# A change to a kernel

A Trainium2 kernel in raw Bass. Each change is traced through the code before it is run; then its result is given, and at the end why.

## The inputs

The reference program's inputs, by name, type and shape:

~~~text
L0_attn_representations: float32 [2, 1024, 128]
L0_attn_Wc: float32 [1280, 128]
L0_attn_bc: float32 [1280]
L0_attn_Wo: float32 [128, 1024]
L0_attn_bo: float32 [128]
L0_ffn_Wg: float32 [8, 128]
L0_ffn_W1: float32 [8, 256, 128]
L0_ffn_W2: float32 [8, 256, 128]
L0_ffn_W3: float32 [8, 128, 256]
L1_attn_a_params: float32 [64]
L1_attn_B_w: float32 [128, 128]
L1_attn_C_w: float32 [128, 128]
L1_attn_D: float32 [128]
L1_ffn_gate_w: float32 [8, 128]
L1_ffn_expert_bias: float32 [8]
L1_ffn_w1: float32 [8, 128, 352]
L1_ffn_w2: float32 [8, 352, 128]
L1_ffn_w3: float32 [8, 128, 352]
L2_attn_Wqkv: float32 [384, 128]
L2_attn_Wproj: float32 [128, 128]
L2_attn_bproj: float32 [128]
L2_ffn_tile_sigs: float32 [8, 32]
L2_ffn_W: float32 [8, 128, 128]
L2_ffn_b: float32 [8, 128]
L3_attn_weight_q: float32 [128, 128]
L3_attn_weight_k: float32 [128, 128]
L3_attn_weight_v: float32 [128, 128]
L3_attn_theta: float32 [128]
L3_ffn_Wg: float32 [128, 8]
L3_ffn_bg: float32 [8]
L3_ffn_W1: float32 [8, 128, 512]
L3_ffn_b1: float32 [8, 512]
L3_ffn_W2: float32 [8, 512, 128]
L3_ffn_b2: float32 [8, 128]
~~~

## The kernel

This version passes the check below. Parts that the changes do not touch are left out, as marked.

~~~python
from contextlib import ExitStack
import numpy as np
import concourse.bass as bass
from concourse import mybir
ALU = mybir.AluOpType
ACT = mybir.ActivationFunctionType
AX = mybir.AxisListType
F32 = mybir.dt.float32
BF16 = mybir.dt.bfloat16
U32 = mybir.dt.uint32
T = 2048
NT = T // 128
NC = 4
CW = 512
NE = 8
EPS = 1e-5
# ... lines 17 to 29 stand in the diff
                  ("wg3", 8), ("th", 1), ("asc", 1), ("dcol", 1), ("bp", 1), ("eb", 8), ("bg", 8),
# ... lines 31 to 41 left out
EARLY = (1, 2, 4, 6, 8, 9)
SCHED = [(g, pr, hf, kt) for g in range(NQ) for pr in range(2) for hf in range(2) for kt in range(8)]
# ... lines 44 to 50 stand in the diff
NG = len(GROUPS)
COPIES = [1 if layer == 3 else 2 for layer, _ in GROUPS]
NTG = [(n * 1024 + NE * (TILE - 1)) // TILE for n in COPIES]
FIRST = [sum(NTG[:q]) for q in range(NG + 1)]
# ... lines 55 to 59 left out
LANES_A = [
# ... lines 61 to 67 left out
    [(78, "gather", 0)],
# ... lines 69 to 75 stand in the diff
    [(71, "end2", 0), (0, "ln", 3, 0)],
# ... lines 77 to 106 left out
    def then_inc(self, *_):
        return self
# ... lines 109 to 111 left out
    def wait_ge(self, sem, value):
        if self.e is not None and self.past.get(id(sem), 0) < value:
            self.e.wait_ge(sem, value)
            self.past[id(sem)] = value
    def mm(self, o, l, r, start=True, stop=True):
        return self.e.matmul(o, l, r, start=start, stop=stop) if self.e else Nothing()
    def tr(self, o, i, idn):
        return self.e.transpose(o, i, idn) if self.e else Nothing()
    def tt(self, o, a, b, op):
        return self.e.tensor_tensor(o, a, b, op) if self.e else Nothing()
    def ts(self, o, a, s0, s1, op0, op1=None):
        if not self.e:
            return Nothing()
        return self.e.tensor_scalar(o, a, s0, None, op0) if op1 is None else self.e.tensor_scalar(o, a, s0, s1, op0, op1)
    def stt(self, o, a, s, b, op0, op1):
        return self.e.scalar_tensor_tensor(out=o, in0=a, scalar=s, in1=b, op0=op0, op1=op1) if self.e else Nothing()
    def red(self, o, a, op, negate=False):
        if not self.e:
            return Nothing()
        return self.e.tensor_reduce(o, a, AX.X, op, negate=True) if negate else self.e.tensor_reduce(o, a, AX.X, op)
    def cp(self, o, a):
        return self.e.tensor_copy(o, a) if self.e else Nothing()
    def rec(self, o, a):
        return self.e.reciprocal(o, a) if self.e else Nothing()
# ... lines 136 to 139 left out
    def scan(self, o, a, b, init, op0, op1):
        return self.e.tensor_tensor_scan(o, a, b, init, op0, op1) if self.e else Nothing()
    def memset(self, o, v):
        return self.e.memset(o, v) if self.e else Nothing()
    def acp(self, o, a):
        return self.e.copy(o, a) if self.e else Nothing()
    def af(self, o, a, fn, **kw):
        return self.e.activation(o, a, fn, **kw) if self.e else Nothing()
    def dma(self, o, i):
        return self.e.dma_start(o, i) if self.e else Nothing()
# ... lines 150 to 160 left out
        e8 = nc.values_load(index, engines=[mybir.EngineType.SP], min_val=0, max_val=NE - 1,
                            skip_runtime_bounds_check_because="the number is held to the last expert where it is made")
# ... lines 163 to 165 left out
        self.new, self.sems, self.place, self.bank = sem, {}, {}, {}
# ... lines 167 to 176 left out
    def up(self, *keys, by=1):
        name = keys[0][0]
        self.n[name] = self.n.get(name, 0) + by
        self.named(name, self.n[name], [k for k in keys if len(k) > 1])
        return self.sem(name), by
    def landed(self, *keys):
        return self.up(*keys, by=16)
    def at(self, *key):
        name, n = self.place.get(key, ("none", 0))
        return self.sem(name), n
    def last(self, name):
        return self.sem(name), self.n.get(name, 0)
    def take(self, ring):
        i = self.turn.get(ring, 0)
        self.turn[ring] = i + 1
        return ring[i % len(ring)]
    def vacant(self, b):
        return self.sem(f"bank{b}_empty"), self.n.get(f"bank{b}_full", 0)
    def filled(self, b, *keys):
        name = f"bank{b}_full"
        self.n[name] = self.n.get(name, 0) + 1
        self.named(name, self.n[name], keys)
        for k in keys:
            self.bank[k] = b
        return self.sem(name), 1
    def emptied(self, key, *keys):
        name, n = self.place[key]
        self.named(name.replace("full", "empty"), n, keys)
        return self.sem(name.replace("full", "empty")), 1
# ... lines 206 to 216 left out
        for _ in range(n if isinstance(n, int) else n[args[0]]):
# ... lines 218 to 232 left out
def _program(nc, A, out, ctx):
# ... lines 234 to 238 left out
    up, landed, at, last = marks.up, marks.landed, marks.at, marks.last
    take, vacant, filled, emptied, bank = marks.take, marks.vacant, marks.filled, marks.emptied, marks.bank
    ps = ctx.enter_context(nc.psum_tensor("ps", [128, 8, CW], F32))
    cf = sb("cf", [128, CF_KEPT])
    cb = sb("cb", [128, CB_N], BF16)
    xs = sb("xs", [128, NT, 128])
    xnT = sb("xnT", [128, T])
    gT = sb("gT", [128, T])
# ... lines 247 to 249 left out
    def C(name):
        o, n = CF_COLS[name]
# ... lines 252 to 258 stand in the diff
    def v3(ap, k):
        return ap.rearrange("p (t k) -> p t k", k=k)
    def bc8(ap):
        return ap.unsqueeze(2).to_broadcast([128, ap.shape[1], 8])
    SM = [0]
    def sm(n):
# ... lines 265 to 270 left out
    gs, g1, g3, oh1, oh2 = (sm(128) for _ in range(5))
    spread0 = sm(64).bitcast(BF16)
    r1, r2, r3, mn_, mt_ = sm(16), sm(16), sm(16), sm(32), sm(32)
# ... lines 274 to 290 left out
    psum_sb = sb("psum_sb", [128, 2048])
# ... lines 292 to 298 left out
    wA = sb("wA", [128, 1280 + 1024])
# ... lines 300 to 303 left out
    bv, bvr = psum_sb[:, 0:1024], psum_sb[:, 1024:2048]
# ... lines 305 to 308 left out
    xsort = [nc.dram_tensor(f"xsort{h}", [NTG[0] * TILE, 128], F32).ap() for h in range(2)]
    ysort = [nc.dram_tensor(f"ysort{h}", [NTG[0] * TILE, 128], F32).ap() for h in range(2)]
    rt = sb("rt", [128, 768])
# ... lines 312 to 315 left out
    pr1 = [area(20400 + 2048 * k, 2048) for k in range(2)]
    pr2 = [area(24496 + 2048 * k, 2048) for k in range(2)]
    pe_sb = pr2[0][0:32, 0:1024]
    qkv = [area(28592 + 384 * k, 384) for k in range(2)]
    sc2 = [area(29360 + 256 * k, 256) for k in range(2)]
    st2 = [area(29872 + 64 * k, 64) for k in range(2)]
    gTT2 = osb_[:, 0:512].bitcast(BF16)
# ... lines 323 to 338 left out
    def M(name):
        o_, n_ = MISC_COLS[name]
        return wA[:, o_:o_ + n_]
    def lnbuf(layer, c):
# ... lines 343 to 352 stand in the diff
    gate3 = [rt[:, 681 + 8 * h:689 + 8 * h] for h in range(2)]
    gap0 = [rt[:, 697 + 8 * h:705 + 8 * h] for h in range(2)]
# ... lines 355 to 372 left out
    def buf(name, J):
        ring = (early if J < FIRST[2] else late)[name]
        return ring[J % len(ring)]
    def weights(J):
        return w_early[J % NW0] if J < FIRST[2] else w_late[(J - FIRST[2]) % NW]
    def w_in(J):
        return f"wa_in{J % NW0}" if J < FIRST[2] else f"w_in{(J - FIRST[2]) % NW}"
    def cols(c):
        return slice(CW * c, CW * c + CW)
# ... lines 382 to 385 left out
    def xtiles(c):
        return xs[:, 4 * c:4 * c + 4, :]
# ... lines 388 to 392 left out
        g, pr, hf, _ = SCHED[8 * u]
        return g, hf, pr, 1024 * (g // 4) + 512 * hf
    def searched(i):
        done = min(i + sum(j < i for j in EARLY), 16 * (NBL - 1))
# ... lines 397 to 402 left out
    def feed_forward(moe, groups):
        slot = 0
        for q in groups:
            while slot < START[q]:
                slot += 1
                yield
# ... lines 409 to 422 stand in the diff
            buf = lnbuf(layer, c)
            b = take(ring[0])
            pe.wait_ge(*vacant(b))
# ... lines 426 to 589 left out
        def tables():
            for k, (l, r) in enumerate(((M("bw"), C("ft")), (M("bw"), C("jft")), (C("fi"), M("cw")),
                                        (C("fij"), M("cw")))):
# ... lines 593 to 598 stand in the diff
            pe.wait_ge(*vacant(b))
            pe.mm(ps[:, b, 0:1], C("sm")[0:64, :], M("asc")[0:64, :]).then_inc(*filled(b, ("omega", 0)))
        def rec(c):
            x_ = xnT[:, cols(c)]
            pe.wait_ge(*at("xn", 1, c))
            pe.wait_ge(*at("mat_sb", 3))
            for k, w_ in enumerate((wt, wjt)):
                b = take(ring[0])
                pe.wait_ge(*vacant(b))
                pe.mm(ps[:, b, :], w_, x_).then_inc(*filled(b, ("bu", c, k)))
                yield
            yield
            yield
            b = take(ring[0])
            pe.wait_ge(*vacant(b))
            pe.wait_ge(*at("rec_dve", c, "states"))
            pe.mm(ps[:, b, :], gt_, bb_[c % 2], stop=False)
            pe.mm(ps[:, b, :], gjt, bj_[c % 2], start=False).then_inc(*filled(b, ("y1", c)))
        def position():
# ... lines 618 to 624 left out
            ins.then_inc(*filled(b, ("pscore", 0)))
            yield
            split_transposes(8, 0, ("pos",))
        def ffn2(c):
# ... lines 629 to 639 stand in the diff
                if e8 >= 1:
                    p = e8 - 1
# ... lines 642 to 650 left out
            ins.then_inc(*filled(5, ("ffn", 2, c)))
        def tile(i):
            k = i % 2
            b = take(ring[0])
            pe.wait_ge(*vacant(b))
            pe.wait_ge(*at("xn", 2, i // 4))
            pe.mm(ps[:, b, 0:384], xnT[:, 128 * i:128 * i + 128], wA[:, 0:384]).then_inc(*filled(b, ("qkv", i)))
            for _ in range(5):
                yield
            b = take(ring[0])
            pe.wait_ge(*vacant(b))
            pe.wait_ge(*at(f"tile{k}_pool", i, "out"))
            pe.tr(ps[:, b, 0:128], ot2[k], ident).then_inc(*filled(b, ("tileT", i)))
# ... lines 664 to 701 left out
        def route(q):
            layer, h = GROUPS[q]
            n = 8 * COPIES[q]
            b = take(ring[0])
            pe.wait_ge(*vacant(b))
            pe.wait_ge(*(at("wg0_in", 0) if layer == 0 else at("misc_in", 0)))
            pe.wait_ge(*at("xn", layer, 2 * h))
            pe.wait_ge(*at("xn", layer, 2 * h + 1))
            for j in range(8):
                i0 = 1024 * h + 128 * j
# ... lines 712 to 726 stand in the diff
                b = take(ring[0])
                pe.wait_ge(*vacant(b))
                pe.wait_ge(*at(f"xsort_in{J % 3}", J))
                x_ = buf("xin", J)
# ... lines 731 to 741 left out
            def up(J, part):
                b = 2 * part if layer == 1 else 2 * (J % 2) + part
                pe.wait_ge(*vacant(b))
                pe.wait_ge(*at("xT_sb", J))
                pe.wait_ge(*at(w_in(J), J))
                for f in range(3 if layer == 1 else 2):
                    o = 384 * part + 128 * f if layer == 1 else 256 * part + 128 * f
                    ins = pe.mm(ps[:, b + f // 2, TILE * (f % 2):TILE * (f % 2) + TILE], weights(J)[:, o:o + 128],
                                buf("xT", J))
# ... lines 751 to 762 stand in the diff
                if j >= 2:
# ... lines 764 to 772 left out
                yield
# ... lines 774 to 780 stand in the diff
                  "ffn2": ffn2, "tile": tile, "att3": att3, "end3": end3, "route": route}
# ... lines 782 to 784 left out
    def vector_program(dve):
        def ln(layer, c):
# ... lines 787 to 955 left out
            dve.tt(xtiles(c), xtiles(c), v3(ps[:, bank["delta", layer, c], :], 128), ALU.add).then_inc(
                *emptied(("delta", layer, c), ("x", layer + 1, c)))
        def end0(c):
# ... lines 959 to 963 left out
            if not under_attention(1, c):
                dve.wait_ge(*at(t, c, "leaky"))
                dve.tt(a, a, xnT[:, cols(c)], ALU.add).then_inc(*up((t,), ("end0", c, "joined")))
# ... lines 967 to 983 stand in the diff
            dve.wait_ge(*at("proj2", c))
            dve.wait_ge(*at("ffn_act", 2, c))
            if c > 0:
                dve.wait_ge(*at("delta", 2, c - 1))
# ... lines 988 to 1111 left out
        def tile(i):
            k = i % 2
            t = f"tile{k}_dve"
            s, mx, ls = sc2[k], st2[k][:, 0:16], st2[k][:, 16:32]
# ... lines 1116 to 1124 stand in the diff
            dve.wait_ge(*at(t, i, "scores"))
            dve.red(mx, s3_, ALU.max, negate=True).then_inc(*up((t, i, "max")))
# ... lines 1127 to 1143 left out
        def att3(c):
# ... lines 1145 to 1158 left out
            for jb in range(nb):
# ... lines 1160 to 1167 left out
                dve.tt(scb[jb % 4][:, i0:512], ps[:, bank["sc3", c, jb], i0:512], dt_sb[:, d0:d0 + 512 - i0],
# ... lines 1169 to 1262 stand in the diff
                n = 512 if layer == 0 else 768
                dve.wait_ge(*at("silu", J))
                dve.wait_ge(*at("hidden_ps", J, 1))
                if J >= 2:
                    dve.wait_ge(*at("yT", J - 2))
                dve.tt(buf("hid", J)[:, 0:n], buf("sil", J)[:, 0:n], two_banks(bank["hidden_ps", J, 1], n),
                       ALU.mult).then_inc(*emptied(("hidden_ps", J, 1), ("hid_dve", J)))
            def y_out(J):
# ... lines 1271 to 1277 stand in the diff
                    dve.wait_ge(*at(f"ysort_out{J % 2}", J - 2))
                src = ps[:, bank["yrow", J], 0:TILE]
# ... lines 1280 to 1326 left out
    def scalar_program(act):
# ... lines 1328 to 1429 left out
        def tile(i):
            k, c = i % 2, i // 4
# ... lines 1432 to 1438 stand in the diff
            act.af(sc2[k], sc2[k], ACT.Exp, scale=0.125).then_inc(*up(("tile_act", i, "exp")))
            for _ in range(3):
# ... lines 1441 to 1450 left out
        def att3(c):
# ... lines 1452 to 1463 left out
            act.wait_ge(*(at("x", 2, 2 + c) if c < 2 else at("delta", 3, c - 2)))
# ... lines 1465 to 1488 stand in the diff
                    else:
                        act.wait_ge(*at("recip_in1", 31))
                        act.wait_ge(*at("sum", 31))
                    act.af(scaled1[h][:, 1024 * k + 128 * i:1024 * k + 128 * i + 128],
                           lnbuf(1, 2 * h + i // 4)[:, 128 * (i % 4):128 * (i % 4) + 128], ACT.Copy,
                           scale=gate1[h][:, 8 * k + i:8 * k + i + 1]).then_inc(*up(("scaled_rows", q, k, i)))
                yield
        def moe(q):
            layer, nt, J0 = GROUPS[q][0], NTG[q], FIRST[q]
# ... lines 1498 to 1534 left out
        def gather(q):
            layer, h = GROUPS[q]
            for k in range(2):
# ... lines 1538 to 1545 left out
                elif layer == 1:
                    act.wait_ge(*at("rows_sum", 1, c))
                    act.af(gT[:, cols(c)], gT[:, cols(c)], ACT.Silu).then_inc(*up(("gather_act",), ("ffn_rows", 1, c)))
                else:
# ... lines 1550 to 1556 stand in the diff
        def feed():
            yield from feed_forward(moe, range(2, NG))
# ... lines 1559 to 1568 left out
    def pool_program(pool):
# ... lines 1570 to 1649 left out
        def end0(c):
# ... lines 1651 to 1655 left out
            pool.tt(a, a, xnT[:, cols(c)], ALU.add).then_inc(*up(("end0_pool",), ("end0", c, "joined")))
        def tile(i):
            k = i % 2
            t = f"tile{k}_pool"
# ... lines 1660 to 1677 stand in the diff
            pool.tt(s3_, s3_, mx.unsqueeze(2).to_broadcast([128, 16, 16]), ALU.add).then_inc(*up((t, i, "shifted")))
# ... lines 1679 to 1685 left out
            yield
# ... lines 1687 to 1697 stand in the diff
                for J in range(FIRST[q - 1] - 3, FIRST[q - 1]):
                    pool.wait_ge(*at(f"xsort_in{J % 3}", J))
            parts = scatters(q)
            for part in parts:
                for k, i in part:
                    if layer == 1:
                        pool.wait_ge(*at("scaled_rows", q, k, i))
                        src = scaled1[h][:, 1024 * k + 128 * i:1024 * k + 128 * i + 128]
                    else:
                        pool.wait_ge(*at("xnT", layer, 2 * h + i // 4))
                        src = lnbuf(layer, 2 * h + i // 4)[:, 128 * (i % 4):128 * (i % 4) + 128]
# ... lines 1709 to 1737 left out
        weave(feed(), LANES_C, {"ln": ln, "tile": tile, "route": route, "gather": gather})
    def sync_program(sp):
        def load_x(c):
# ... lines 1741 to 1750 stand in the diff
                k4 = (2 * (2 * b + 1) + ty) % 4
                sp.wait_ge(*at(f"scr_out{(2 * 2 * b + ty) % 4}", 2 * b, ty))
                sp.wait_ge(*at(f"scr_out{k4}", 2 * b + 1, ty))
# ... lines 1754 to 1784 left out
        def max0():
            stack(0, range(4))
            for _ in range(19):
                yield
# ... lines 1789 to 1805 stand in the diff
        def unit_tail(u, k):
# ... lines 1807 to 1809 left out
            rec = rec_sb[:, 512 * m:512 * m + 512]
# ... lines 1811 to 1869 left out
        def load_rows(J, q):
# ... lines 1871 to 1873 left out
            sp.dma(v3(buf("xin", J), 128), xsort[GROUPS[q][1]][r:r + TILE, :].rearrange("(k p) d -> p k d", p=128)
                   ).then_inc(*landed((f"xsort_in{J % 3}", J)))
# ... lines 1876 to 1882 stand in the diff
            for J in range(FIRST[q], FIRST[q] + 3):
                load_rows(J, q)
        def moe(q):
            nt, J0 = NTG[q], FIRST[q]
# ... lines 1887 to 1935 left out
def constants():
    f = np.zeros((128, CF_N), np.float64)
    def put(name, a):
        o, _ = CF_COLS[name]
# ... lines 1940 to 1946 left out
    J = np.zeros((128, 128))
# ... lines 1948 to 1960 left out
    S = np.concatenate([s, s], 1)
# ... lines 1962 to 1971 left out
    put("seg16", np.tile((np.arange(128) % 16 > 0).astype(np.float64), (128, 1)))
    put("seg8", np.tile((np.arange(64) % 8 > 0).astype(np.float64), (128, 1)))
    put("steps", np.tile(256.0 * np.arange(4), (128, 1)))
    put("tiles", np.tile(1.0 * np.arange(15), (128, 1)))
    put("w8", np.tile(8.0 - np.arange(8), (128, 1)))
    one = 0x3F80
    b = np.zeros((128, CB_N), np.uint16)
# ... lines 1979 to 1987 stand in the diff
        return np.ascontiguousarray(w.reshape(-1, k, w.shape[-1]).transpose(1, 0, 2).reshape(k, -1))
# ... lines 1989 to 2015 left out
             "bg": np.tile(a["L3_ffn_bg"], (128, 1)), "sig": a["L2_ffn_tile_sigs"].T,
# ... lines 2017 to 2036 left out
~~~

## The check

Each version is built for the chip and then run in the instruction-level simulator with its race detector on. The run must end, and the outputs must be finite and agree with the reference within bounds. A version can fail by a data race, a semaphore race, a deadlock, NaN or inf, wrong values, a read of memory that it has not written, or a refusal by the build. The simulator fills memory that was never written with NaN and refuses most reads of bytes that still belong to an earlier tile.

## Change 1, to the kernel above

~~~diff
--- before.py
+++ after.py
@@ -17,13 +17,15 @@
 BIG = -3.0e38
 CF_COLS = {}
 _off = 0
-for _name, _n in (("ident", 128), ("ft", 128), ("jft", 128), ("fi", 128), ("fij", 128), ("sm", 128),
-                  ("w8", 8), ("seg16", 128), ("seg8", 64), ("steps", 4), ("tiles", 15), ("pe", 1024), ("dt", 1024)):
+for _name, _n in (("ident", 128), ("w8", 8), ("seg16", 128), ("seg8", 64), ("steps", 4), ("tiles", 15), ("ft", 128),
+                  ("jft", 128), ("fi", 128), ("fij", 128), ("sm", 128), ("pe", 1024), ("dt", 1024)):
     CF_COLS[_name] = (_off, _n)
     _off += _n
 CF_N = _off
 CF_KEPT = CF_COLS["pe"][0]
-CB_N = 128 + NE * 128 + 256
+CF_EARLY = CF_COLS["ft"][0]
+CB_EARLY = 384
+CB_N = CB_EARLY + NE * 128
 MISC_COLS = {}
 _off = 0
 for _name, _n in (("wqkvp", 512), ("wq", 128), ("wk", 128), ("wv", 128), ("bw", 128), ("cw", 128), ("wg1", 8),
@@ -44,7 +46,7 @@
 NBL = 2 * NQ
 STEPS = {"ln": 3, "qk": 7, "v": 2, "max0": 20, "end0": 3, "tables": 14, "rec": 5,
          "bias": 1, "bias0": 1, "position": 3, "end1": 2, "ffn2": 9, "tile": 6, "end2": 2, "l3start": 2, "att3": (8, 12, 8, 12),
-         "end3": 3, "route": (10, 10, 30, 10, 8, 8), "gather": 2, "first": 1,
+         "end3": 3, "route": (7, 7, 34, 8, 6, 7), "gather": 2, "first": 1,
          "tail0": 4}
 TILE = 256
 GROUPS = ((0, 0), (0, 1), (1, 0), (1, 1), (3, 0), (3, 1))
@@ -69,7 +71,7 @@
 ]
 LANES_B = [
     [(134, "slowly", 2, "end0", 0), (0, "slowly", 2, "ln", 1, 0), (0, "slowly", 2, "end0", 1),
-     (0, "slowly", 2, "ln", 1, 1), (0, "route", 2), (0, "first", 2)],
+     (0, "slowly", 2, "ln", 1, 1), (0, "slowly", 2, "route", 2), (0, "first", 2)],
     [(0, "gather", 1)],
 ]
 LANES_C = [
@@ -252,7 +254,7 @@
         return cf[:, o:o + n]
     ident = C("ident")
     identb = cb[:, 0:128]
-    below, onesb = (cb[:, CB_N - 256 + 128 * i:CB_N - 128 + 128 * i] for i in range(2))
+    below, onesb = (cb[:, 128 + 128 * i:256 + 128 * i] for i in range(2))
     def area(off, n):
         assert off + n <= AR, (off, n)
         return ar[:, off:off + n]
@@ -343,10 +345,9 @@
         if layer == 3:
             return rec_sb[:, 512:1024] if c % 2 == 0 else lrow[:, :]
         return rec_sb[:, 0:512] if layer == 2 else acc_sb[:, CW * c:CW * c + CW]
-    ohs, ins_ = (rt[:, 64 * i:64 * i + 64].bitcast(BF16) for i in range(2))
-    Rs, cmps = rt[:, 128:256], rt[:, 256:288]
-    cs, cums, bases, ejs, sls = rt[:, 288:296], rt[:, 296:304], rt[:, 304:312], rt[:, 312:327], rt[:, 327:343]
-    cmts = rt[:, 343:463]
+    ohs = rt[:, 0:64].bitcast(BF16)
+    Rs = rt[:, 128:256]
+    cums, bases = rt[:, 296:304], rt[:, 304:312]
     experts = [rt[:, 463 + 15 * q:478 + 15 * q].bitcast(U32) for q in range(NG)]
     slots = [rt[:, 553 + 16 * q:569 + 16 * q].bitcast(U32) for q in range(NG)]
     gate1 = [rt[:, 649 + 16 * h:665 + 16 * h] for h in range(2)]
@@ -409,14 +410,14 @@
             for _ in moe(q):
                 slot += 1
                 yield
-    def spread(q, n):
-        return range(n if q == 2 else 0)
+    def choice_steps(q):
+        return (2, 2, 14, 3, 1, 2)[q]
     def scatters(q):
         every = [(k, i) for k in range(COPIES[q]) for i in range(8)]
         n = 1 if q == 2 else 4
         return [every[i:i + n] for i in range(0, len(every), n)]
     def tensor_program(pe):
-        ring = [(5, 6, 7)]
+        ring = [(4, 5, 6, 7)]
         def ln(layer, c):
             for _ in range(2):
                 yield
@@ -593,6 +594,7 @@
                 b = take(ring[0])
                 pe.wait_ge(*vacant(b))
                 pe.wait_ge(*at("misc_in", 0))
+                pe.wait_ge(*at("const2_in", 1))
                 pe.mm(ps[:, b, 0:128], l, r).then_inc(*filled(b, ("mat", k)))
                 yield
             b = take(ring[0])
@@ -629,11 +631,12 @@
             x_ = slice(CW * (c % 2), CW * (c % 2) + CW)
             pe.wait_ge(*at("xn", 2, c))
             pe.wait_ge(*at("gT", "pos"))
+            pe.wait_ge(*at("const2_in", 1))
             for e8 in range(NE + 1):
                 if e8 < NE:
                     b = take(ring[0])
                     pe.wait_ge(*vacant(b))
-                    pe.mm(ps[:, b, :], cb[0:24, 128 + 128 * e8:256 + 128 * e8], gTT2[0:24, x_]).then_inc(
+                    pe.mm(ps[:, b, :], cb[0:24, CB_EARLY + 128 * e8:CB_EARLY + 128 + 128 * e8], gTT2[0:24, x_]).then_inc(
                         *filled(b, ("spread", c, e8)))
                 if e8 == 1:
                     pe.wait_ge(*vacant(5))
@@ -712,15 +715,13 @@
                 ins = pe.mm(ps[:, b, 8 * j:8 * j + 8], xnT[:, i0:i0 + 128],
                             (wg0, M("wg1"), None, M("wg3"))[layer])
             ins.then_inc(*filled(b, ("gscore", q)))
-            for _ in range(4):
-                yield
-            yield from spread(q, 5)
+            for _ in range(choice_steps(q)):
+                yield
             b = take(ring[0])
             pe.wait_ge(*vacant(b))
-            pe.wait_ge(*at("route_dve", q, "counted"))
-            pe.mm(ps[:, b, 0:8 * n], below, ohs[:, 0:8 * n], stop=False)
-            pe.mm(ps[:, b, 0:8 * n], onesb, ins_[:, 0:8 * n], start=False)
-            pe.mm(ps[:, b, 8 * n:8 * n + 8], onesb, ins_[:, n - 1:8 * n:n]).then_inc(*filled(b, ("ranks", q)))
+            pe.wait_ge(*(at("route_dve", q, "chosen") if q != 2 else at("route_pool", q, "chosen")))
+            pe.mm(ps[:, b, 0:8 * n], below, ohs[:, 0:8 * n])
+            pe.mm(ps[:, b, 128:128 + 8 * n], onesb, ohs[:, 0:8 * n]).then_inc(*filled(b, ("ranks", q)))
         def moe(q):
             layer, nt = GROUPS[q][0], NTG[q]
             def x_turned(J):
@@ -751,12 +752,13 @@
                 ins.then_inc(*filled(b, ("hidden_ps", J, part)))
             def down(J):
                 n, o = ((2, 512), (3, 768), None, (4, 512))[layer]
-                pe.wait_ge(*vacant(4))
+                b = take(ring[0])
+                pe.wait_ge(*vacant(b))
                 pe.wait_ge(*at("hid_act" if layer == 3 else "hid_dve", J))
                 for f in range(n):
-                    ins = pe.mm(ps[:, 4, 0:TILE], weights(J)[:, o + 128 * f:o + 128 * f + 128],
+                    ins = pe.mm(ps[:, b, 0:TILE], weights(J)[:, o + 128 * f:o + 128 * f + 128],
                                 buf("hid", J)[:, TILE * f:TILE * f + TILE], start=f == 0, stop=f == n - 1)
-                ins.then_inc(*filled(4, ("yT", J)))
+                ins.then_inc(*filled(b, ("yT", J)))
             J0 = FIRST[q]
             x_turned(J0)
             for j in range(nt + 1):
@@ -774,7 +776,7 @@
             y_turned(J0 + nt - 1)
             yield
         def feed():
-            ring[0] = (6, 7)
+            ring[0] = (4, 6, 7)
             yield from feed_forward(moe, range(2, NG))
         stages = {"ln": ln, "qk": qk, "v": v, "max0": max0, "tail0": tail0,
                   "end0": end0, "end1": end1, "end2": end2, "tables": tables, "rec": rec, "position": position,
@@ -967,17 +969,12 @@
             yield
             blend(0, c)
         def blend(layer, c):
-            t = psum_sb[:, 1024 + 512 * (c % 2):1536 + 512 * (c % 2)] if layer else gT[:, cols(c)]
+            t = ps[:, bank["delta", layer, c], :]
             dve.wait_ge(*at("delta", layer, c))
             dve.wait_ge(*at("ffn_rows", layer, c))
-            if layer == 1:
-                dve.wait_ge(*at("sum", 31))
-            if layer == 3 or layer == 1 and c >= 2:
-                dve.wait_ge(*(at("x", layer + 1, c - 2) if c >= 2 else at("x", 2, c + 2)))
-            dve.tt(t, ps[:, bank["delta", layer, c], :], gT[:, cols(c)], ALU.mult).then_inc(
-                *emptied(("delta", layer, c), ("gated", layer, c)))
+            dve.tt(t, t, gT[:, cols(c)], ALU.mult).then_inc(*up(("blend_dve", layer, c), ("gated", layer, c)))
             dve.wait_ge(*at("gated", layer, c))
-            dve.tt(xtiles(c), xtiles(c), v3(t, 128), ALU.add).then_inc(*up(("x_dve",), ("x", layer + 1, c)))
+            dve.tt(xtiles(c), xtiles(c), v3(t, 128), ALU.add).then_inc(*emptied(("delta", layer, c), ("x", layer + 1, c)))
         def end1(c):
             blend(1, c)
         def end2(c):
@@ -1116,9 +1113,18 @@
             s3_ = s.rearrange("p (h g) -> p h g", g=16)
             p1 = pr1[k].rearrange("p (a d) -> p a d", d=8)
             p2 = pr2[k].rearrange("p (a g) -> p a g", g=16)
-            yield
-            yield
-            dve.wait_ge(*at(f"tile{k}_pool", i, "qk"))
+            q4 = ps[:, bank["qkv", i], 0:128].rearrange("p (h d) -> p h d", d=8)
+            k4 = qkv[k][:, 128:256].rearrange("p (g d) -> p g d", d=8)
+            dve.wait_ge(*at("qkv_sb", i))
+            if i < 2:
+                dve.wait_ge(*at("sorted1", 3))
+            else:
+                dve.wait_ge(*at(t, i - 2, "scores"))
+            dve.tt(pr1[k].rearrange("p (h g d) -> p h g d", h=16, g=16), q4.unsqueeze(2).to_broadcast([128, 16, 16, 8]),
+                   k4.unsqueeze(1).to_broadcast([128, 16, 16, 8]), ALU.mult).then_inc(*emptied(("qkv", i), ("qk", i)))
+            yield
+            yield
+            dve.wait_ge(*at("qk", i))
             if i >= 2:
                 dve.wait_ge(*at(f"tile{k}_pool", i - 2, "av"))
             dve.red(s, p1, ALU.add).then_inc(*up((t, i, "scores")))
@@ -1169,94 +1175,143 @@
                        ALU.mult).then_inc(*emptied(("sc3", c, jb), ("decayed", c, jb)))
         def end3(c):
             blend(3, c)
-        def route(q):
-            layer, h = GROUPS[q]
-            n = 8 * COPIES[q]
-            s, a, g = (v3(x[:, 64 * h:64 * h + 64], 8) for x in (gs, g1, g3))
-            m, q1, m2 = (x[:, 8 * h:8 * h + 8] for x in (r1, r2, r3))
+        def counted(q):
+            n, nt = 8 * COPIES[q], NTG[q]
             t = "route_dve"
-            oh, before, R_ = ohs[:, 0:8 * n], ins_[:, 0:8 * n], Rs[:, 0:8 * n]
             def done(ins, *key):
                 ins.then_inc(*(up((t,), (t, q, *key)) if key else up((t,))))
                 dve.wait_ge(*last(t))
-            def hot(k):
-                return oh.rearrange("p (e v) -> p v e", v=n)[:, 8 * k:8 * k + 8, :]
-            def first(sc, k, m_):
+            def pcol(o, k):
+                return ps[:, bank["ranks", q], o:o + k]
+            def by_expert(ap):
+                return ap.rearrange("p (e v) -> p e v", v=n)
+            oh = ohs[:, 0:8 * n]
+            row, incl = pcol(0, 8 * n), pcol(256, 8 * n)
+            cmp4, cs, cumsp, sls, ejs = pcol(384, 32), pcol(416, 8), pcol(424, 8), pcol(432, n), pcol(448, nt)
+            dve.wait_ge(*at("ranks", q))
+            done(dve.scan(incl, C("seg16" if n == 16 else "seg8"), pcol(128, 8 * n), 0.0, ALU.mult, ALU.add))
+            done(dve.tt(cmp4.rearrange("p (e k) -> p e k", k=4), incl[:, n - 1:8 * n:n].unsqueeze(2).to_broadcast([128, 8, 4]),
+                        C("steps").unsqueeze(1).to_broadcast([128, 8, 4]), ALU.is_gt))
+            done(dve.red(cs, cmp4.rearrange("p (e k) -> p e k", k=4), ALU.add))
+            dve.scan(cums, cs, C("w8"), 0.0, ALU.add, ALU.bypass).then_inc(*up((t,)))
+            done(dve.scan(cumsp, cs, C("w8"), 0.0, ALU.add, ALU.bypass))
+            done(dve.tt(bases, cums, cs, ALU.subtract))
+            done(dve.stt(by_expert(Rs[:, 0:8 * n]), bases.unsqueeze(2).to_broadcast([128, 8, n]), float(TILE),
+                         by_expert(row), ALU.mult, ALU.add))
+            done(dve.tt(row, Rs[:, 0:8 * n], incl, ALU.add))
+            done(dve.tt(row, row, oh, ALU.mult))
+            done(dve.red(sls, row.rearrange("p (e v) -> p v e", v=n), ALU.add))
+            done(dve.cp(slots[q][:, 0:n], sls), "slots")
+            cmt = pcol(128, 8 * nt).rearrange("p (j e) -> p j e", e=8)
+            done(dve.tt(cmt, cumsp.unsqueeze(1).to_broadcast([128, nt, 8]),
+                        C("tiles")[:, 0:nt].unsqueeze(2).to_broadcast([128, nt, 8]), ALU.is_le))
+            done(dve.red(ejs, cmt, ALU.add))
+            dve.ts(experts[q][:, 0:nt], ejs, float(NE - 1), None, ALU.min).then_inc(
+                *emptied(("ranks", q), ("experts", q)))
+        def hot(q, k):
+            n = 8 * COPIES[q]
+            return ohs[:, 0:8 * n].rearrange("p (e v) -> p v e", v=n)[:, 8 * k:8 * k + 8, :]
+        def route(q):
+            if q == 2:
+                return route_beside(q)
+            return route_alone(q)
+        def route_alone(q):
+            layer, h = GROUPS[q]
+            m, q1, m2 = (x[:, 8 * h:8 * h + 8] for x in (r1, r2, r3))
+            t = "route_dve"
+            def done(ins, *key):
+                ins.then_inc(*(up((t,), (t, q, *key)) if key else up((t,))))
+                dve.wait_ge(*last(t))
+            def first(sc, k, m_, *key):
                 done(dve.red(m_, sc, ALU.max))
                 done(dve.tt(g, sc, bc8(m_), ALU.is_equal))
                 done(dve.tt(g, g, C("w8").unsqueeze(1).to_broadcast([128, 8, 8]), ALU.mult))
-                yield from spread(q, 1)
                 done(dve.red(q1, g, ALU.max))
-                done(dve.tt(hot(k), g, bc8(q1), ALU.is_equal))
+                done(dve.tt(hot(q, k), g, bc8(q1), ALU.is_equal), *key)
             dve.wait_ge(*at("gscore", q))
             dve.wait_ge(*(at("const_in", 1) if layer == 0 else at("misc_in", 0)))
+            if q >= 2:
+                dve.wait_ge(*at("experts", q - 1))
             src = v3(ps[:, bank["gscore", q], 0:64], 8)
-            ins = (dve.cp(s, src) if layer < 3 else
-                   dve.tt(s, src, M("bg").unsqueeze(1).to_broadcast([128, 8, 8]), ALU.add))
-            ins.then_inc(*emptied(("gscore", q), ("gscore_sb", q)))
-            dve.wait_ge(*at("gscore_sb", q))
+            if q == 4:
+                s, g = src, v3(ps[:, bank["gscore", q], 64:128], 8)
+                done(dve.tt(s, s, M("bg").unsqueeze(1).to_broadcast([128, 8, 8]), ALU.add))
+            else:
+                s, a, g = (v3(x[:, 64 * h:64 * h + 64], 8) for x in (gs, g1, g3))
+                ins = (dve.cp(s, src) if layer < 3 else
+                       dve.tt(s, src, M("bg").unsqueeze(1).to_broadcast([128, 8, 8]), ALU.add))
+                ins.then_inc(*emptied(("gscore", q), ("gscore_sb", q)))
+                dve.wait_ge(*at("gscore_sb", q))
             if layer == 0:
-                yield from first(s, 0, m)
-                done(dve.stt(a, hot(0), BIG, s, ALU.mult, ALU.add))
-                yield
-                yield from first(a, 1, m2)
+                first(s, 0, m)
+                done(dve.stt(a, hot(q, 0), BIG, s, ALU.mult, ALU.add))
+                yield
+                first(a, 1, m2, "chosen")
                 done(dve.tt(gap0[h], m2, m, ALU.subtract), "gap")
-                yield
-                yield
             else:
                 done(dve.red(m, s, ALU.max, negate=True))
                 done(dve.tt(s, s, bc8(m), ALU.add), "shifted")
-                yield
-                yield
+                if q != 4:
+                    yield
                 dve.wait_ge(*at("route_act", q))
                 done(dve.red(m, s, ALU.add))
                 done(dve.rec(m, m))
                 done(dve.tt(s, s, bc8(m), ALU.mult))
-            if layer == 0:
-                pass
-            elif layer == 1:
-                done(dve.tt(a, s, M("eb").unsqueeze(1).to_broadcast([128, 8, 8]), ALU.add))
-                yield from spread(q, 1)
-                for k in range(2):
-                    yield from first(a, k, m)
-                    if k == 0:
-                        done(dve.stt(a, hot(0), BIG, a, ALU.mult, ALU.add))
-                        yield
-                    done(dve.tt(g, hot(k), s, ALU.mult))
-                    done(dve.red(gate1[h][:, 8 * k:8 * k + 8], g, ALU.add), "gate", k)
-                    yield from spread(q, 1)
-            else:
-                yield
-                yield from first(s, 0, gate3[h])
-            done(dve.scan(before, C("seg16" if n == 16 else "seg8"), oh, 0.0, ALU.mult, ALU.add), "counted")
-            yield
-            dve.wait_ge(*at("ranks", q))
-            b = bank["ranks", q]
-            done(dve.tt(cmps.rearrange("p (e k) -> p e k", k=4),
-                        ps[:, b, 8 * n:8 * n + 8].unsqueeze(2).to_broadcast([128, 8, 4]),
-                        C("steps").unsqueeze(1).to_broadcast([128, 8, 4]), ALU.is_gt))
-            done(dve.red(cs, cmps.rearrange("p (e k) -> p e k", k=4), ALU.add))
-            done(dve.scan(cums, cs, cs, 0.0, ALU.add, ALU.bypass))
-            done(dve.tt(bases, cums, cs, ALU.subtract))
-            dve.stt(R_.rearrange("p (e v) -> p e v", v=n), bases.unsqueeze(2).to_broadcast([128, 8, n]), float(TILE),
-                    ps[:, b, 0:8 * n].rearrange("p (e v) -> p e v", v=n), ALU.mult, ALU.add).then_inc(
-                *emptied(("ranks", q), ("ranks_sb", q)))
-            dve.wait_ge(*at("ranks_sb", q))
-            yield from spread(q, 1)
-            done(dve.tt(R_, R_, oh, ALU.mult))
-            done(dve.red(sls[:, 0:n], R_.rearrange("p (e v) -> p v e", v=n), ALU.add))
-            done(dve.cp(slots[q][:, 0:n], sls[:, 0:n]), "slots")
-            yield from spread(q, 1)
-            nt = NTG[q]
-            cmt = cmts[:, 0:8 * nt].rearrange("p (j e) -> p j e", e=8)
-            done(dve.tt(cmt, cums.unsqueeze(1).to_broadcast([128, nt, 8]),
-                        C("tiles")[:, 0:nt].unsqueeze(2).to_broadcast([128, nt, 8]), ALU.is_le))
-            done(dve.red(ejs[:, 0:nt], cmt, ALU.add))
-            done(dve.ts(experts[q][:, 0:nt], ejs[:, 0:nt], float(NE - 1), None, ALU.min), "experts")
+                if layer == 1:
+                    done(dve.tt(a, s, M("eb").unsqueeze(1).to_broadcast([128, 8, 8]), ALU.add))
+                    for k in range(2):
+                        first(a, k, m, *(("chosen",) if k else ()))
+                        if k == 0:
+                            done(dve.stt(a, hot(q, 0), BIG, a, ALU.mult, ALU.add))
+                        done(dve.tt(g, hot(q, k), s, ALU.mult))
+                        ins = dve.red(gate1[h][:, 8 * k:8 * k + 8], g, ALU.add)
+                        if k == 0:
+                            done(ins, "gate", k)
+                            yield
+                        else:
+                            ins.then_inc(*up((t,), ("gate", q)))
+                else:
+                    first(s, 0, gate3[h], "chosen")
+                    dve.red(q1, g, ALU.max).then_inc(
+                        *(emptied(("gscore", q), ("gate", q)) if q == 4 else up((t,), ("gate", q))))
+            yield
+            counted(q)
             if layer == 0:
                 dve.wait_ge(*at("route_act", q))
                 done(dve.ts(share0[h], gap0[h], 1.0, None, ALU.add))
                 done(dve.rec(share0[h], share0[h]), "share")
+        def route_beside(q):
+            layer, h = GROUPS[q]
+            s, a, g = (v3(x[:, 64 * h:64 * h + 64], 8) for x in (gs, g1, g3))
+            m, q1 = r1[:, 8 * h:8 * h + 8], r2[:, 8 * h:8 * h + 8]
+            t = "route_dve"
+            dve.wait_ge(*at("gscore", q))
+            dve.cp(s, v3(ps[:, bank["gscore", q], 0:64], 8)).then_inc(*emptied(("gscore", q), ("gscore_sb", q)))
+            dve.wait_ge(*at("gscore_sb", q))
+            dve.red(m, s, ALU.max, negate=True).then_inc(*up((t, q, "top")))
+            for _ in range(4):
+                yield
+            dve.wait_ge(*at("route_act", q))
+            dve.red(m, s, ALU.add).then_inc(*up((t, q, "sum")))
+            dve.wait_ge(*at(t, q, "sum"))
+            dve.rec(m, m).then_inc(*up((t, q, "share")))
+            yield
+            yield
+            dve.wait_ge(*at("route_pool", q, "biased"))
+            dve.red(m, a, ALU.max).then_inc(*up((t, q, "max", 0)))
+            for k in range(2):
+                yield
+                yield
+                dve.wait_ge(*at("route_pool", q, "weighed", k))
+                dve.red(q1, g, ALU.max).then_inc(*up((t, q, "which", k)))
+                yield
+                yield
+                dve.wait_ge(*at("route_pool", q, "gated", k))
+                dve.red(gate1[h][:, 8 * k:8 * k + 8], g, ALU.add).then_inc(
+                    *(up((t,), (t, q, "gate", k)) if k == 0 else up((t,), ("gate", q))))
+                if k == 0:
+                    dve.red(m, a, ALU.max).then_inc(*up((t, q, "max", 1)))
+            counted(q)
         def moe(q):
             layer, nt, J0 = GROUPS[q][0], NTG[q], FIRST[q]
             def product(J):
@@ -1271,7 +1326,7 @@
                 dve.wait_ge(*at("yT", J))
                 if J >= 2:
                     dve.wait_ge(*at("yrow", J - 2))
-                dve.cp(buf("yT", J), ps[:, 4, 0:TILE]).then_inc(*emptied(("yT", J), ("yT_sb", J)))
+                dve.cp(buf("yT", J), ps[:, bank["yT", J], 0:TILE]).then_inc(*emptied(("yT", J), ("yT_sb", J)))
             def rows(J):
                 dve.wait_ge(*at("yrow", J))
                 if J >= 2:
@@ -1432,7 +1487,8 @@
             act.wait_ge(*at("qkv", i))
             if i >= 2:
                 act.wait_ge(*at(f"tile{k}_pool", i - 2, "av"))
-            act.acp(qkv[k], ps[:, bank["qkv", i], 0:384]).then_inc(*emptied(("qkv", i), ("qkv_sb", i)))
+                act.wait_ge(*at("qk", i - 2))
+            act.acp(qkv[k][:, 128:384], ps[:, bank["qkv", i], 128:384]).then_inc(*up(("qkv_sb", i)))
             yield
             yield
             act.wait_ge(*at(f"tile{k}_pool", i, "shifted"))
@@ -1465,24 +1521,27 @@
             act.acp(s3b[c % 2], ps[:, 5, :]).then_inc(*emptied(("pv3", c, nb - 1), ("s3", c)))
         def route(q):
             layer, h = GROUPS[q]
-            s = gs[:, 64 * h:64 * h + 64]
-            yield
             if layer == 0:
                 yield
                 yield
                 act.wait_ge(*at("route_dve", q, "gap"))
                 act.af(gap0[h], gap0[h], ACT.Exp).then_inc(*up(("route_act", q)))
                 return
-            act.wait_ge(*at("route_dve", q, "shifted"))
+            for _ in range({2: 3, 4: 0}.get(q, 1)):
+                yield
+            if q != 4:
+                s = gs[:, 64 * h:64 * h + 64]
+            else:
+                s = ps[:, bank["gscore", q], 0:64]
+            act.wait_ge(*at("route_pool" if q == 2 else "route_dve", q, "shifted"))
             act.af(s, s, ACT.Exp).then_inc(*up(("route_act", q)))
             if layer == 3:
                 return
-            for _ in range(4):
-                yield
-            yield from spread(q, 7)
+            for _ in range(14 if q == 2 else 3):
+                yield
             for part in scatters(q):
                 for k, i in part:
-                    act.wait_ge(*at("route_dve", q, "gate", k))
+                    act.wait_ge(*(at("gate", q) if k else at("route_dve", q, "gate", 0)))
                     act.wait_ge(*at("xnT", 1, 2 * h + i // 4))
                     if q == 2:
                         act.wait_ge(*at("pvd", 127))
@@ -1550,7 +1609,7 @@
                     for i in range(4 * k, 4 * k + 4):
                         g = gT[:, 128 * (8 * h + i):128 * (8 * h + i) + 128]
                         act.wait_ge(*at(f"rows_in{i}", q, i))
-                        act.wait_ge(*at("route_dve", q, "counted"))
+                        act.wait_ge(*at("gate", q))
                         ins = act.af(g, g, ACT.Silu, scale=gate3[h][:, i:i + 1])
                         ins.then_inc(*(up(("gather_act",), ("ffn_rows", 3, c)) if i % 4 == 3 else up(("gather_act",))))
                 yield
@@ -1660,18 +1719,11 @@
             q_ = qkv[k]
             mx, ls = st2[k][:, 0:16], st2[k][:, 16:32]
             s3_ = sc2[k].rearrange("p (h g) -> p h g", g=16)
-            q4 = q_[:, 0:128].rearrange("p (h d) -> p h d", d=8).unsqueeze(2).to_broadcast([128, 16, 16, 8])
-            k4 = q_[:, 128:256].rearrange("p (g d) -> p g d", d=8).unsqueeze(1).to_broadcast([128, 16, 16, 8])
             v4 = q_[:, 256:384].rearrange("p (g d) -> p d g", d=8).unsqueeze(1)
             s4 = s3_.unsqueeze(2)
             o4 = pr2[k].rearrange("p (h d g) -> p h d g", h=16, d=8)
-            pool.wait_ge(*at("qkv_sb", i))
-            if i >= 2:
-                pool.wait_ge(*at(f"tile{k}_dve", i - 2, "scores"))
-            else:
+            if i < 2:
                 pool.wait_ge(*at("pscore", 0))
-                pool.wait_ge(*at("sorted1", 3))
-            pool.tt(pr1[k].rearrange("p (h g d) -> p h g d", h=16, g=16), q4, k4, ALU.mult).then_inc(*up((t, i, "qk")))
             yield
             yield
             pool.wait_ge(*at(f"tile{k}_dve", i, "max"))
@@ -1687,11 +1739,52 @@
             pool.wait_ge(*at(f"tile{k}_dve", i, "recip"))
             pool.wait_ge(*at(f"tile{k}_dve", i, "summed"))
             pool.tt(v3(ot2[k], 8), v3(ot2[k], 8), bc8(ls), ALU.mult).then_inc(*up((t, i, "out")))
+        def choices(q):
+            layer, h = GROUPS[q]
+            s, a, g = (v3(x[:, 64 * h:64 * h + 64], 8) for x in (gs, g1, g3))
+            m, q1 = r1[:, 8 * h:8 * h + 8], r2[:, 8 * h:8 * h + 8]
+            n, t = 8 * COPIES[q], "route_pool"
+            def hot(k):
+                return ohs[:, 0:8 * n].rearrange("p (e v) -> p v e", v=n)[:, 8 * k:8 * k + 8, :]
+            def done(ins, *key):
+                ins.then_inc(*(up((t,), (t, q, *key)) if key else up((t,))))
+                pool.wait_ge(*last(t))
+            yield
+            yield
+            pool.wait_ge(*at("route_dve", q, "top"))
+            pool.tt(s, s, bc8(m), ALU.add).then_inc(*up((t, q, "shifted")))
+            for _ in range(3):
+                yield
+            pool.wait_ge(*at("route_dve", q, "share"))
+            done(pool.tt(s, s, bc8(m), ALU.mult))
+            done(pool.tt(a, s, M("eb").unsqueeze(1).to_broadcast([128, 8, 8]), ALU.add), "biased")
+            for k in range(2):
+                yield
+                yield
+                pool.wait_ge(*at("route_dve", q, "max", k))
+                if k:
+                    pool.wait_ge(*at("route_dve", q, "gate", 0))
+                done(pool.tt(g, a, bc8(m), ALU.subtract))
+                done(pool.ts(g, g, 0.0, None, ALU.is_equal))
+                done(pool.tt(g, g, C("w8").unsqueeze(1).to_broadcast([128, 8, 8]), ALU.mult), "weighed", k)
+                yield
+                yield
+                pool.wait_ge(*at("route_dve", q, "which", k))
+                done(pool.tt(g, g, bc8(q1), ALU.subtract))
+                done(pool.ts(hot(k), g, 0.0, None, ALU.is_equal), *(("chosen",) if k else ()))
+                if k == 0:
+                    done(pool.ts(g, hot(0), BIG, None, ALU.mult))
+                    done(pool.tt(a, a, g, ALU.add))
+                done(pool.tt(g, hot(k), s, ALU.mult), "gated", k)
+            for _ in range(4):
+                yield
         def route(q):
             layer, h = GROUPS[q]
-            for _ in range(5):
-                yield
-            yield from spread(q, 7)
+            if q == 2:
+                yield from choices(q)
+            else:
+                for _ in range(choice_steps(q) + 1):
+                    yield
             pool.wait_ge(*at("route_dve", q, "slots"))
             pool.wait_ge(*at(f"clear{h}_in", 0))
             if q >= 2:
@@ -1741,10 +1834,12 @@
             sp.dma(xtiles(c), xv[:, 4 * c:4 * c + 4, :]).then_inc(*landed((f"x_in{c}", 0)))
         def clear(h):
             n = NTG[0] * TILE
-            for r in range(0, n, 1024):
-                k = min(1024, n - r)
-                sp.dma(xsort[h][r:r + k, :], A["x"][0, 0:k, :]).then_inc(
-                    *landed((f"clear{h}_in", 0) if r + k == n else (f"clear{h}_in",)))
+            if h == 0:
+                sp.wait_ge(*at("x_in0", 0))
+            for r in range(0, n, 512):
+                k = min(512, n - r) // 128
+                sp.dma(xsort[h][r:r + 128 * k, :].rearrange("(p t) d -> p t d", p=128), xs[:, 0:k, :]).then_inc(
+                    *landed((f"clear{h}_in", 0) if r + 128 * k == n else (f"clear{h}_in",)))
         def stack(g, heads):
             b, q, s = g // 4, g % 4, g % 3
             for ty in range(2):
@@ -1789,17 +1884,19 @@
             rows_in(0)
         def feed0():
             load_x(0)
-            sp.dma(cf[:, :], A["cf"][:, 0:CF_KEPT]).then_inc(*landed(("const_in",)))
+            sp.dma(cf[:, 0:CF_EARLY], A["cf"][:, 0:CF_EARLY]).then_inc(*landed(("const_in",)))
+            load_x(1)
             sp.dma(wg0, A["L0_Wg"]).then_inc(*landed(("wg0_in", 0)))
-            load_x(1)
-            sp.dma(cb[:, :], A["cb"].bitcast(BF16)).then_inc(*landed(("const_in", 1)))
-            sp.dma(bv, A["L0_bv"].partition_broadcast(128)).then_inc(*landed(("bv_in", 0)))
+            sp.dma(cb[:, 0:CB_EARLY], A["cb"].bitcast(BF16)[:, 0:CB_EARLY]).then_inc(*landed(("const_in", 1)))
             sp.dma(bias_qk[:, :], A["L0_bqk"]).then_inc(*landed(("wa0_in",)))
             sp.dma(wA[:, 0:1280], A["L0_WcT"]).then_inc(*landed(("wa0_in", 0)))
+            sp.dma(bv[0:96, :], A["L0_bv"].partition_broadcast(96)).then_inc(*landed(("bv_in", 0)))
             load_x(2)
+            load_x(3)
             clear(0)
-            load_x(3)
             clear(1)
+            sp.dma(cf[:, CF_EARLY:CF_KEPT], A["cf"][:, CF_EARLY:CF_KEPT]).then_inc(*landed(("const2_in",)))
+            sp.dma(cb[0:24, CB_EARLY:CB_N], A["cb"].bitcast(BF16)[0:24, CB_EARLY:CB_N]).then_inc(*landed(("const2_in", 1)))
             sp.dma(bo[:, :], A["L0_bo"]).then_inc(*landed(("wb0_in",)))
             sp.dma(wA[:, 1280:2304], A["L0_WoT"]).then_inc(*landed(("wb0_in", 0)))
             yield from feed_forward(moe, range(2))
@@ -1876,7 +1973,7 @@
         def ahead(q):
             return 5 if GROUPS[q][0] == 0 else 3
         def first(q):
-            sp.wait_ge(*at("route_dve", q, "experts"))
+            sp.wait_ge(*at("experts", q))
             for J in range(FIRST[q], FIRST[q] + ahead(q)):
                 load_w(J, q)
             sp.wait_ge(*at(f"sorted{GROUPS[q][1]}", q))
@@ -1979,9 +2076,9 @@
     b[:, 0:128] = one * np.eye(128, dtype=np.uint16)
     for e in range(NE):
         for r in range(3):
-            b[8 * r + e, 128 + 128 * e:256 + 128 * e] = one
-    b[:, CB_N - 256:CB_N - 128] = 0xBF80 * (np.arange(128)[:, None] >= np.arange(128)[None, :])
-    b[:, CB_N - 128:] = one
+            b[8 * r + e, CB_EARLY + 128 * e:CB_EARLY + 128 + 128 * e] = one
+    b[:, 128:256] = 0xBF80 * (np.arange(128)[:, None] >= np.arange(128)[None, :])
+    b[:, 256:384] = one
     return f.astype(np.float32), b
 def layouts(a):
     def blocks(w, k):
~~~

### Trace

1. Hunks in order.
   - Constants: `cf` is reordered with the early columns first. `cb` becomes identity/below/ones, then the spread blocks.
   - `STEPS["route"]` changes, and lane B's route 2 becomes slow.
   - `ins_`, `cmps`, `cs`, `ejs`, `cmts`, `sls` leave `rt`.
   - `spread` becomes `choice_steps`. Bank 4 joins the ring, and `down` takes a ring bank.
   - `tables` and `ffn2` wait for `const2_in`.
   - Ranks become two separate matmuls. `blend` works in the delta bank.
   - The tile q·k product moves from Pool to DVE, and ACT copies columns 128:384 only.
   - DVE routing splits into `counted`, `route_alone` and `route_beside`; Pool gains `choices`.
   - `clear` copies from `xs`. `feed0` is reordered, and `bv` loads 96 partitions.
   - `experts` and `gate` become their own keys.

2. Constants. `const_in` receives two DMAs, and ("const_in", 1) lands at 32, so that wait needs both complete. `w8`, `seg16`, `seg8`, `steps`, `tiles` and `ident` all lie before `ft`. `ft` to `sm` and the spread blocks wait for ("const2_in", 1), also 32. The omega matmul reads `sm` after the same PE has passed that wait. `ffn2` reads `cb[0:24, ...]`, exactly the rows loaded. CB_N is still 1408.

3. Does the rank arithmetic survive? Bank columns 0:8n get below·oh, minus the in-tile count at or after a row. Columns 128:128+8n get per-tile counts. The segmented scan gives inclusive counts in `incl`. `Rs` = 256·bases + row, then `row = Rs + incl`, the same sum as before. Both matmuls start, and the second clears bits but not data, as the Trainium skill's PSUM page says; nothing accumulates afterwards. The values agree.

4. Does the layout fit? For n=16, `incl` is 256:384, `cmp4` 384:416, `cs` 416:424, `cumsp` 424:432, `sls` 432:448, and `ejs` 448:463 as nt = 4088//256 = 15. `cmt` is 128:248, over counts already scanned. All stay under 512.

5. The PSUM page allows a VectorE instruction one PSUM tensor input, the second being read as zeros. Checked:
   - scan: seg in SBUF, counts in PSUM.
   - `cmp4`: incl in PSUM, steps in SBUF. `bases`: cums in SBUF, cs in PSUM.
   - stt: bases in SBUF, row in PSUM. `row`: Rs then oh from SBUF.
   - `cmt`: cumsp in PSUM, tiles in SBUF. This explains the duplicate `cums` in SBUF for `bases`.
   - q==4: `s` in PSUM against bg and m in SBUF, and `g` in PSUM against w8 in SBUF.
   - `blend`: t against gT, then xs against t.
   - tile: q4 in PSUM, k4 in SBUF.
   No pair is double, and every PSUM output is fp32.

6. Route 2 across engines, by step index. DVE 0 "top"; Pool 2 "shifted"; ACT 3 exp; DVE 4 "share"; Pool 5 "biased"; DVE 6 max 0; Pool 7 weighed; DVE 8 which; Pool 9 gated; DVE 10 gate 0 and max 1; Pool 11; DVE 12; Pool 13 "chosen" and gated 1; DVE 14 and PE 14 (`choice_steps` 14). In this chain each wait on another engine looks to an earlier index, except DVE's waits on PE: at 0 for `gscore`, and at 14 for `ranks`, where PE waits for Pool 13. Pool then yields 4 and scatters in 16 parts: 17+16 = 33, within 34. ACT: 3+14+16 = 33.

7. Overwrites in that chain. `m` is rewritten by max 0 after "biased", when Pool has finished reading the share. Max 1 is issued after gated 0, which follows the add into `a`. Pool k=1 rewrites `g` after `at("route_dve", q, "gate", 0)`, DVE's last read. `ohs` written by Pool follows "top", which DVE issues after counting group 1, where it waited for ranks. `M("eb")` is covered by PE's `misc_in` wait before gscore 2. Pool touches no PSUM here.

8. Other routes. q=0,1: chosen at index 1, ranks at 2; Pool 3+4 = 7. q=3: shifted 0, exp 1, chosen 2, ranks 3; ACT 1+3+4 = 8. q=4: all choices in step 0, ranks 1, with the gscore bank held until `emptied(("gscore", q), ("gate", q))`; ACT works in that bank between two waited DVE steps, so no collision. q=5: chosen 1, ranks 2. `("gate", q)` exists for q=2..5, covering `gather` and both scaled-row copies.

9. Tile. ACT reads the qkv bank first, and `dve.wait_ge(*at("qkv_sb", i))` keeps DVE off until then. DVE alone empties it. Overwriting k columns at i+2 is held by `act.wait_ge(*at("qk", i - 2))`. `pr1` waits for scores i−2, or for `sorted1` when i<2; Pool keeps `pscore` for `pr2`, where `pe_sb` lies. q columns 0:128 of `qkv` have no remaining printed reader.

10. `blend` no longer writes `psum_sb`, so its reuse waits lose their subject. The product waits for "gated" before the add, and the bank empties at the add. The `x` key now counts on a bank's empty semaphore; the next fill waits for that count, so only one increment can meet it.

11. `clear`. n = 3840: seven pieces with k=4, one with k=2, shapes [128,k,128] on both sides. `x_in0` is waited, covering xs tiles 0:4. Could a later write of `xtiles(0)` race these reads? `blend(0, 0)` needs ffn_rows 0, after group 0's scatter, which waits for `clear0_in`. For clear 1, Pool waits for `clear1_in` in route 1; gather 0 starts at slot 78, but its Pool placement relative to route 1 is not printed. The order is plausible, not proven.

12. Bank 4. `take` and `vacant` guard it like the rest, and `y_out` reads `bank["yT", J]`. `ffn2` accumulates in bank 5 with ring (4,6,7), so its spreads avoid that bank.

13. `bv[0:96, :]`: its readers are left out. A read of all 128 partitions would meet memory never written.

14. Weighing: no printed line shows a fault. Residual risks are unseen `bv` readers, the clear 1 reads of `xs`, and a cycle through the slower lane. The riskiest new access is DVE's PSUM read of qkv beside ACT, closed by `dve.wait_ge(*at("qkv_sb", i))`. The forecast is a pass.

Verdict before the run: it passes the check (chance of passing: 73 in 100).

### Result

The version passed the check.

## Why change 1 passed

A near version failed with a data race:

~~~text
PsumBankConflict: PSUM bank conflict (core 0): DVE READ(ps) and the earlier PE WRITE(ps) both use PSUM bank 4, partitions 0-31, and nothing orders them: the earlier instruction is PE instruction #2591 and engine DVE is only synchronized with PE instructions through #2590.
Prior Instruction I-3892 :  PE Matmult wait:S[bank7_empty]>=113 out=[dt.float32@ps_set+2304:[[4096, 128], [1, 128]]] in=[dt.float32@wA_set:[[2304, 128], [1, 128]], dt.float32@xnT_set:[[2048, 128], [1, 128]]] start_tensor_calc=True stop_tensor_calc=True tile_size=(128, 128) tile_position=(0, 0) 
[cut]
~~~

From that version to this one (the hunks that bear on the fault; 2 others are left out):

~~~diff
--- before.py
+++ after.py
@@ -658,8 +658,5 @@
             pe.wait_ge(*vacant(b))
             pe.wait_ge(*at("xn", 2, i // 4))
-            if i >= 2:
-                pe.wait_ge(*at(f"tile{k}_dve", i - 2, "qk"))
-            pe.mm(ps[:, 4, 256 + 128 * k:384 + 128 * k], xnT[:, 128 * i:128 * i + 128], wA[:, 0:128])
-            pe.mm(ps[:, b, 0:256], xnT[:, 128 * i:128 * i + 128], wA[:, 128:384]).then_inc(*filled(b, ("qkv", i)))
+            pe.mm(ps[:, b, 0:384], xnT[:, 128 * i:128 * i + 128], wA[:, 0:384]).then_inc(*filled(b, ("qkv", i)))
             for _ in range(5):
                 yield
@@ -756,10 +753,11 @@
             def down(J):
                 n, o = ((2, 512), (3, 768), None, (4, 512))[layer]
-                pe.wait_ge(*vacant(4))
+                b = take(ring[0])
+                pe.wait_ge(*vacant(b))
                 pe.wait_ge(*at("hid_act" if layer == 3 else "hid_dve", J))
                 for f in range(n):
-                    ins = pe.mm(ps[:, 4, 0:TILE], weights(J)[:, o + 128 * f:o + 128 * f + 128],
+                    ins = pe.mm(ps[:, b, 0:TILE], weights(J)[:, o + 128 * f:o + 128 * f + 128],
                                 buf("hid", J)[:, TILE * f:TILE * f + TILE], start=f == 0, stop=f == n - 1)
-                ins.then_inc(*filled(4, ("yT", J)))
+                ins.then_inc(*filled(b, ("yT", J)))
             J0 = FIRST[q]
             x_turned(J0)
@@ -1116,7 +1114,6 @@
             p1 = pr1[k].rearrange("p (a d) -> p a d", d=8)
             p2 = pr2[k].rearrange("p (a g) -> p a g", g=16)
-            q4 = ps[:, 4, 256 + 128 * k:384 + 128 * k].rearrange("p (h d) -> p h d", d=8)
+            q4 = ps[:, bank["qkv", i], 0:128].rearrange("p (h d) -> p h d", d=8)
             k4 = qkv[k][:, 128:256].rearrange("p (g d) -> p g d", d=8)
-            yield
             dve.wait_ge(*at("qkv_sb", i))
             if i < 2:
@@ -1125,7 +1122,8 @@
                 dve.wait_ge(*at(t, i - 2, "scores"))
             dve.tt(pr1[k].rearrange("p (h g d) -> p h g d", h=16, g=16), q4.unsqueeze(2).to_broadcast([128, 16, 16, 8]),
-                   k4.unsqueeze(1).to_broadcast([128, 16, 16, 8]), ALU.mult).then_inc(*up((t, i, "qk")))
-            yield
-            dve.wait_ge(*at(t, i, "qk"))
+                   k4.unsqueeze(1).to_broadcast([128, 16, 16, 8]), ALU.mult).then_inc(*emptied(("qkv", i), ("qk", i)))
+            yield
+            yield
+            dve.wait_ge(*at("qk", i))
             if i >= 2:
                 dve.wait_ge(*at(f"tile{k}_pool", i - 2, "av"))
@@ -1329,5 +1327,5 @@
                 if J >= 2:
                     dve.wait_ge(*at("yrow", J - 2))
-                dve.cp(buf("yT", J), ps[:, 4, 0:TILE]).then_inc(*emptied(("yT", J), ("yT_sb", J)))
+                dve.cp(buf("yT", J), ps[:, bank["yT", J], 0:TILE]).then_inc(*emptied(("yT", J), ("yT_sb", J)))
             def rows(J):
                 dve.wait_ge(*at("yrow", J))
@@ -1490,6 +1488,6 @@
             if i >= 2:
                 act.wait_ge(*at(f"tile{k}_pool", i - 2, "av"))
-                act.wait_ge(*at(f"tile{k}_dve", i - 2, "qk"))
-            act.acp(qkv[k][:, 128:384], ps[:, bank["qkv", i], 0:256]).then_inc(*emptied(("qkv", i), ("qkv_sb", i)))
+                act.wait_ge(*at("qk", i - 2))
+            act.acp(qkv[k][:, 128:384], ps[:, bank["qkv", i], 128:384]).then_inc(*up(("qkv_sb", i)))
             yield
             yield
~~~

The riskiest new access is DVE's read of q straight from PSUM in `tile`. It holds because q, k and v share one ring bank and one handshake. PE waits `vacant(b)` before `ps[:, b, 0:384]`. ACT copies columns 128:384 and raises `qkv_sb`. DVE waits for that, and its product alone returns the bank with `emptied(("qkv", i), ("qk", i))`, so PE cannot refill it under either reader.

The near version put q in bank 4 at `256 + 128 * k`, guarded by the k/v bank's `vacant(b)` and the `qk` of tile i-2. Neither waits for other DVE reads of bank 4. The message's offset 2304 is 4·512 + 256, the k=0 slot, and that write waits on `bank7_empty`, not on bank 4. DVE was synchronized only through PE #2590, one before. The DVE read is likely `y_out` taking `ps[:, 4, 0:TILE]`, with #2590 the last `down` matmul. The message does not say.

Disjoint columns do not help. The Trainium skill's PSUM page and the message agree that two engines on one bank and quadrant collide. Here `down` also takes a ring bank and `y_out` reads `bank["yT", J]`, so every printed PE fill of bank 4 passes its `vacant` wait.

On a chip. No chip run of this version is shown, and a pass in the simulator leaves that open.

The trace in hindsight. The forecast was right. Steps 9 and 12 decided it: DVE alone empties the qkv bank, and bank 4 is guarded by `take` and `vacant`. Step 14 names only `qkv_sb`, which keeps ACT and DVE apart; the near version had that wait too, so the bank's return by DVE matters as much. Step 8 is false in "covering `gather` and both scaled-row copies": for k=0 ACT waits `at("route_dve", q, "gate", 0)`, and only k=1 uses `("gate", q)`. Step 10 names the wrong waiter in "The product waits for": the product raises `gated`, and the add waits for it. Steps 11 and 13 rested on left-out lines. In the simulator the pass settles the `bv` rows, the second clear's reads of `xs` and the feared cycle.

To carry over. When a change makes a second engine read a PSUM bank directly, check that the last reader returns the bank, and that every later fill of that bank, even at disjoint columns, is ordered after that return.
